# A change to a kernel

A Trainium2 kernel in raw Bass. Each change is traced through the code before it is run; then its result is given, and at the end why.

## The inputs

The reference program's inputs, by name, type and shape:

~~~text
L0_attn_a_x: float32 [16, 256, 128]
L0_attn_a_W_qkv: float32 [128, 6144]
L0_attn_a_W_out: float32 [1024, 128]
L0_attn_b_w_kv_down: float32 [128, 128]
L0_attn_b_w_kv_up: float32 [128, 2048]
L0_attn_b_w_q: float32 [128, 1024]
L0_attn_b_w_out: float32 [1024, 128]
L0_ffn_Wg: float32 [128, 8]
L0_ffn_bg: float32 [8]
L0_ffn_W1: float32 [8, 128, 256]
L0_ffn_b1: float32 [8, 256]
L0_ffn_W2: float32 [8, 256, 128]
L0_ffn_b2: float32 [8, 128]
L0_ffn_gamma: float32 [128]
L0_ffn_beta: float32 [128]
L1_attn_a_Wq: float32 [128, 128]
L1_attn_a_bq: float32 [128]
L1_attn_a_Wk: float32 [128, 128]
L1_attn_a_bk: float32 [128]
L1_attn_a_Wv: float32 [128, 128]
L1_attn_a_bv: float32 [128]
L1_attn_a_Wo: float32 [128, 128]
L1_attn_a_bo: float32 [128]
L1_attn_a_Whel: float32 [16, 64, 8]
L1_attn_a_bhel: float32 [16, 64]
L1_attn_b_Wv: float32 [128, 128]
L1_attn_b_Wo: float32 [128, 128]
L1_attn_b_Wg: float32 [16, 128]
L1_attn_b_Wb: float32 [16, 128]
L1_ffn_gate_w: float32 [8, 128]
L1_ffn_shared_gate: float32 [256, 128]
L1_ffn_shared_up: float32 [256, 128]
L1_ffn_shared_down: float32 [128, 256]
L1_ffn_r_gate: float32 [8, 256, 128]
L1_ffn_r_up: float32 [8, 256, 128]
L1_ffn_r_down: float32 [8, 128, 256]
~~~

## The kernel

This version passes the check below. Parts that the changes do not touch are left out, as marked.

~~~python
# ... lines 1 to 4 stand in the diff
BF16 = mybir.dt.bfloat16
I32 = mybir.dt.int32
ACT = mybir.ActivationFunctionType
ALU = mybir.AluOpType
AX = mybir.AxisListType
P = 128
BATCH = 16
SEQ = 256
TOK = BATCH * SEQ
TILES = TOK // P
HEADS = 16
PAIRS = HEADS // 2
STEPS = PAIRS * BATCH
TRI = 3 * P
EXPERTS = 8
CELLS = TILES * EXPERTS
U32 = mybir.dt.uint32
NEG = -3.0e38
def reached(eng, sem, count):
    if not isinstance(count, int) or count > 0:
        eng.wait_ge(sem, count)
# ... lines 26 to 50 left out
    def sb(self, name, shape, dt=F32):
        return self.ctx.enter_context(self.nc.sbuf_tensor(f"{self.name}_{name}", shape, dt))
    def bank(self, name, shape=(P, 512), dt=F32):
        return self.ctx.enter_context(self.nc.psum_tensor(f"{self.name}_{name}", list(shape), dt))
    def sem(self, name):
        s = self.nc.alloc_semaphore(f"{self.name}_{name}")
        self.sems.append(s)
        return s
# ... lines 59 to 67 left out
        def sb(name, shape, dt=F32):
            return ctx.enter_context(nc.sbuf_tensor(name, shape, dt))
        self.X = sb("X", [P, TILES, P])
        self.XN = sb("XN", [P, TILES, P])
        self.XNT = sb("XNT", [P, TOK])
        self.ident = sb("ident", [P, P])
        self.ident16 = sb("ident16", [P, P], BF16)
        self.future16 = sb("future16", [P, P], BF16)
class Routing:
    ROW = P + 1
    ROW2 = P + 2
    def __init__(self, nc, ctx):
        def sb(name, shape, dt=F32):
            return ctx.enter_context(nc.sbuf_tensor(name, shape, dt))
        self.tiles = TILES + EXPERTS - 1
        self.tiles2 = 2 * TILES + EXPERTS - 1
        self.ones = sb("rt_ones", [P, P])
        self.before = sb("rt_before", [P, P])
        self.same = sb("rt_same", [P, EXPERTS])
        self.earlier = sb("rt_earlier", [P, 2, CELLS])
# ... lines 88 to 90 left out
        self.token = sb("rt_token", [P, 2, TILES])
        self.slots = [nc.dram_tensor(f"rt_slots{i}", (self.tiles * P, self.ROW), F32).ap() for i in range(2)]
        self.slots2 = [nc.dram_tensor(f"rt_pairs{i}", (self.tiles2 * P, self.ROW2), F32).ap() for i in range(2)]
        self.back = nc.dram_tensor("rt_back", (2 * TOK + self.tiles2 * P, P), F32).ap()
def load_and_constants(nc, sh, rt, empty, x):
    with Phase(nc, "ld") as ph:
        loaded, zeroed, made = ph.sem("loaded"), ph.sem("zeroed"), ph.sem("made")
        filled, same_ok, spread, cut = (ph.sem(x) for x in ("filled", "same_ok", "spread", "cut"))
        with nc.Block() as block:
            @block.sync
            def _(sp):
                sp.dma_start(sh.X[:], x.rearrange("b (h p) c -> p (b h) c", p=P)).then_inc(loaded, 16)
                sp.wait_ge(loaded, 16)
            @block.gpsimd
            def _(pool):
                nc.gpsimd.memset(sh.ident[:], 0.0).then_inc(zeroed, 1)
# ... lines 107 to 116 left out
                nc.gpsimd.memset(rt.ones[:], 1.0).then_inc(filled, 1)
                nc.gpsimd.memset(rt.before[:], 1.0).then_inc(filled, 1)
# ... lines 119 to 140 left out
            def _(dve):
# ... lines 142 to 145 left out
                for c in range(2):
                    nc.vector.tensor_copy(rt.earlier[:, c, :].rearrange("p (t e) -> p t e", e=EXPERTS),
                                          rt.same[:].unsqueeze(1).broadcast_to([P, TILES, EXPERTS])).then_inc(spread, 1)
# ... lines 149 to 166 left out
def tile_statistics(nc, dve, st, src, stats):
    with dve.Fori(0, TILES // 8) as m:
        for i in range(8):
            t = 8 * m + i
            nc.vector.bn_stats(st[:, bass.ds(t, 1), :].rearrange("p a s -> p (a s)"),
                               src[:, bass.ds(t, 1), :].rearrange("p a c -> p (a c)")).then_inc(stats, 1)
    dve.wait_ge(stats, TILES)
def layernorm(nc, sh, name):
    G = TILES // 4
    with Phase(nc, name) as ph:
        st, mean, rstd, work = ph.sb("st", [P, TILES, 6]), ph.sb("mean", [P, TILES]), ph.sb("rstd", [P, TILES]), \
            ph.sb("work", [P, 7, TILES])
        turned = ph.bank("turned", (P, 4, 512))
        stats, chain, sqrt_in, sqrt_done = ph.sem("stats"), ph.sem("chain"), ph.sem("sqrt_in"), ph.sem("sqrt_done")
# ... lines 181 to 206 left out
def lookahead_attention(nc, sh, rt, empty, W_qkv, W_out):
    D = 64
    SCALE = D ** -0.5
    with Phase(nc, "aa") as ph:
# ... lines 211 to 229 left out
        look_mm, term_mm, score_mm, su_mm, turned, out_mm, y_mm = (
            ph.sem(x) for x in ("look_mm", "term_mm", "score_mm", "su_mm", "turned", "out_mm", "y_mm"))
        th_look_ok, th_su_ok, exp_ok, heads_ok = (ph.sem(x) for x in ("th_look_ok", "th_su_ok", "exp_ok", "heads_ok"))
        look_ok, term_ok, gated_ok, minus_ok, inv_ok, prob_ok, probT_ok, added = (
# ... lines 234 to 236 left out
        with nc.Block() as block:
# ... lines 238 to 430 left out
            def _(dve):
# ... lines 432 to 440 left out
                def gate(n, h):
# ... lines 442 to 496 left out
def latent_attention(nc, sh, hw, w_down, w_up, w_q, w_out):
    SCALE = 64 ** -0.5
    HD = HEADS * 64
    CHUNKS = TOK // 512
    with Phase(nc, "ab") as ph:
# ... lines 502 to 518 left out
        with nc.Block() as block:
            @block.sync
            def _(sp):
# ... lines 522 to 524 left out
                for p in turns(sp, PAIRS):
# ... lines 526 to 530 left out
                    sp.dma_start(wo[:], w_out[bass.ds(p * P, P), :]).then_inc(wo_in, 16)
                hw.load(sp, hel_zeroed, hel_loaded)
            @block.gpsimd
            def _(pool):
                def stage(n, k):
                    reached(pool, projected, 2 * (n - 1))
                    nc.gpsimd.tensor_copy(xs[:, k, :], latT[:, bass.ds((n % BATCH) * SEQ, SEQ)]).then_inc(staged, 1)
# ... lines 538 to 554 left out
                pool.wait_ge(lat_ok, CHUNKS)
                skewed(pool, STEPS, 2, body)
            @block.tensor
            def _(pe):
# ... lines 559 to 607 left out
                def output(n):
# ... lines 609 to 614 left out
                    ins.then_inc(y_mm, 1)
# ... lines 616 to 635 left out
                pe.wait_ge(lat_ok, CHUNKS)
                skewed(pe, STEPS, 3, body)
            @block.scalar
            def _(act):
                def keep(n, k, j):
                    act.wait_ge(projected, 2 * n + j + 1)
                    if j == 0:
                        reached(act, score_mm, 2 * n - 2)
                        nc.scalar.activation(qkv[:, k, 0:2, :].rearrange("p i s -> p (i s)"), proj[:, 0, :],
                                             ACT.Copy).then_inc(kept, 1)
                    else:
                        reached(act, out_mm, n - 1)
                        nc.scalar.activation(qkv[:, k, 2, :], proj[:, 1, 0:SEQ], ACT.Copy).then_inc(kept, 1)
                def exps(n, h):
                    act.wait_ge(low_ok, 2 * n + h + 1)
                    reached(act, turned, 2 * n + h - 1)
                    for t, (a, b) in enumerate(((0, P), (P, TRI))):
                        nc.scalar.activation(prob[:, h, a:b], ps_score[:, h, a:b], ACT.Exp, bias=low[:, h, t:t + 1],
                                             accum_out=total[:, h, t:t + 1]).then_inc(exp_ok, 1)
# ... lines 655 to 664 left out
                for c in range(CHUNKS):
                    act.wait_ge(lat_mm, c + 1)
                    nc.scalar.activation(latT[:, c * 512:(c + 1) * 512], proj[:, c % 2, :], ACT.Copy).then_inc(lat_ok, 1)
                skewed(act, STEPS, 1, body)
            @block.vector
            def _(dve):
# ... lines 671 to 676 left out
                def invert(n, h):
                    dve.wait_ge(exp_ok, 2 * (2 * n + h) + 2)
# ... lines 679 to 688 left out
                def add(n):
                    dve.wait_ge(y_mm, n + 1)
                    x = sh.X[:, bass.ds((n % BATCH) * 2, 2), :]
                    nc.vector.tensor_tensor(x, x, ps_out[:, 1, 0:SEQ].rearrange("p (t c) -> p t c", t=2),
                                            ALU.add).then_inc(added, 1)
# ... lines 694 to 697 left out
                    if o:
                        invert(n - 2, 1)
                    if a:
                        maximum(n - 1, 0)
                        maximum(n - 1, 1)
                    if o:
                        keep_turned(n - 2, 0)
                        keep_turned(n - 2, 1)
                    if a:
                        invert(n - 1, 0)
                    if y:
                        add(n - 3)
                skewed(dve, STEPS, 3, body)
# ... lines 711 to 722 stand in the diff
            "logit", "hit", "first", "second", "gate", "spot"))
        m1, m2, best, e = (ph.sb(x, [P, TILES]) for x in ("m1", "m2", "best", "e"))
        gateT = ph.sb("gateT", [E, TOK])
        amount = ph.sb("amount", [P, 2, P])
        padded = ph.sb("padded", [P, E], I32)
        prod = ph.sb("prod", [P, E, E])
        ends, base = ph.sb("ends", [P, E]), ph.sb("base", [P, E])
# ... lines 730 to 750 stand in the diff
        st, mean, rstd, work = ph.sb("st", [P, TILES, 6]), ph.sb("mean", [P, TILES]), ph.sb("rstd", [P, TILES]), \
# ... lines 752 to 757 stand in the diff
            @block.sync
            def _(sp):
# ... lines 760 to 798 stand in the diff
                    pool.wait_ge(home_ok, i + 1)
                    for j in range(lo, hi):
                        pool.wait_ge(y_ok, j + 1)
                        nc.gpsimd.indirect_dma_start(
# ... lines 803 to 812 stand in the diff
                for t in range(TILES):
# ... lines 814 to 849 stand in the diff
                        pe.wait_ge(arrived[part_of(j)], 16)
                    nc.tensor.transpose(ps_t[:, j % 2, 0:P], xin[:, j, 2:P + 2], sh.ident[:]).then_inc(x_mm, 1)
                def up(j):
                    owners[j] = nc.tensor.value_load(owner[0:1, j:j + 1], min_val=0, max_val=E - 1)
                    pe.wait_ge(x_ok, j + 1)
                    nc.tensor.matmul(ps_up[:, j % 2, 0:F], xT[:, j % 2, :],
                                     w1[:, bass.ds(owners[j], 1), :].rearrange("p a c -> p (a c)"),
                                     start=True, stop=True).then_inc(up_mm, 1)
                def turn_h(j):
                    pe.wait_ge(bias_ok, j + 1)
                    for i in range(2):
                        ins = nc.tensor.transpose(ps_h[:, j % 2, i * P:(i + 1) * P], hid[:, j % 2, i * P:(i + 1) * P],
                                                  sh.ident[:])
                    ins.then_inc(h_mm, 1)
                def lower(j):
                    pe.wait_ge(h_ok, j + 1)
                    reached(pe, y_ok, j - 1)
                    for i in range(2):
                        ins = nc.tensor.matmul(
                            ps_y[:, j % 2, 0:P], hidT[:, j % 2, i * P:(i + 1) * P],
# ... lines 870 to 878 stand in the diff
                    if 0 <= n - 3 < ROUTED:
                        turn_h(n - 3)
                    if 0 <= n - 4 < ROUTED:
                        lower(n - 4)
                    if 0 <= n - 1 < ROUTED:
                        up(n - 1)
# ... lines 885 to 903 stand in the diff
                    nc.scalar.activation(xT[:, j % 2, :], ps_t[:, j % 2, 0:P], ACT.Copy).then_inc(x_ok, 1)
                def relu(j):
                    act.wait_ge(h_mm, j + 1)
                    reached(act, y_mm, j - 1)
                    nc.scalar.activation(hidT[:, j % 2, :], ps_h[:, j % 2, 0:F], ACT.Relu).then_inc(h_ok, 1)
                for n in range(ROUTED + 3):
                    if n < ROUTED:
                        keep_x(n)
                    if 0 <= n - 3 < ROUTED:
                        relu(n - 3)
            @block.vector
            def _(dve):
                wide = [P, TILES, E]
                count = [0]
                def then(ins):
                    count[0] += 1
                    ins.then_inc(chain, 1)
                    dve.wait_ge(chain, count[0])
                def choose(onehot, top):
                    then(nc.vector.tensor_reduce(top[:], logit[:], AX.X, ALU.max))
                    then(nc.vector.tensor_tensor(hit[:], logit[:], top[:].unsqueeze(2).broadcast_to(wide), ALU.is_equal))
                    then(nc.vector.tensor_tensor(hit[:], hit[:], rt.prefer[:].unsqueeze(1).broadcast_to(wide), ALU.mult))
                    then(nc.vector.tensor_reduce(best[:], hit[:], AX.X, ALU.max))
                    then(nc.vector.tensor_tensor(onehot[:], hit[:], best[:].unsqueeze(2).broadcast_to(wide), ALU.is_equal))
                dve.wait_ge(wl, 48)
                dve.wait_ge(logit_mm, 1)
                then(nc.vector.tensor_tensor(logit[:], ps_t[:, 0, 0:CELLS].rearrange("p (t e) -> p t e", e=E),
                                             bgb[:].unsqueeze(1).broadcast_to(wide), ALU.add))
                choose(first, m1)
# ... lines 933 to 944 stand in the diff
                then(nc.vector.tensor_tensor(prod[:], padded[:].unsqueeze(1).broadcast_to([P, E, E]), rt.upto[:], ALU.mult))
                then(nc.vector.tensor_reduce(ends[:], prod[:], AX.X, ALU.add))
                then(nc.vector.tensor_tensor(base[:], ends[:], padded[:], ALU.subtract))
                then(nc.vector.tensor_tensor(spot[:], ps_t[:, 0, 0:CELLS].rearrange("p (t e) -> p t e", e=E),
                                             base[:].unsqueeze(1).broadcast_to(wide), ALU.add))
                then(nc.vector.tensor_tensor(logit[:], spot[:], first[:], ALU.mult))
                then(nc.vector.tensor_tensor(spot[:], spot[:], second[:], ALU.mult))
                then(nc.vector.tensor_reduce(place[:, 0, :], logit[:], AX.X, ALU.add))
                then(nc.vector.tensor_reduce(place[:, 1, :], spot[:], AX.X, ALU.add))
                nc.vector.tensor_copy(slot[:], place[:]).then_inc(slot_ok, 1)
                dve.wait_ge(weights_ok, 1)
                then(nc.vector.tensor_tensor(first[:], first[:], weight1.unsqueeze(2).broadcast_to(wide), ALU.mult))
# ... lines 957 to 971 stand in the diff
                    reached(dve, h_mm, j - 1)
                    nc.vector.tensor_tensor(hid[:, j % 2, :], ps_up[:, j % 2, 0:F],
                                            b1b[:, bass.ds(e_, 1), :].rearrange("p a c -> p (a c)"), ALU.add
                                            ).then_inc(bias_ok, 1)
                def keep_y(j):
                    dve.wait_ge(y_mm, j + 1)
# ... lines 978 to 996 stand in the diff
            def _(dve):
                dve.wait_ge(stats, TILES)
                row_statistics(nc, dve, st, mean, rstd, work, chain2, sqrt_in, sqrt_done)
                with dve.Fori(0, TILES // 8) as m:
                    for i in range(8):
                        t = 8 * m + i
                        a, x = (buf[:, bass.ds(t, 1), :].rearrange("p a c -> p (a c)") for buf in (acc, sh.X))
                        nc.vector.scalar_tensor_tensor(out=a, in0=a, scalar=mean[:, bass.ds(t, 1)], in1=gam[:],
                                                       op0=ALU.subtract, op1=ALU.mult).then_inc(centred, 1)
                    for i in range(8):
                        t = 8 * m + i
                        a, x = (buf[:, bass.ds(t, 1), :].rearrange("p a c -> p (a c)") for buf in (acc, sh.X))
# ... lines 1009 to 1015 left out
def routed_mixture(nc, sh, ew, rt, slots, name, gate_w):
    E, F = EXPERTS, 256
    CHUNKS = TOK // 512
    ROUTED = rt.tiles
    PARTS = ((0, 4), (4, 16), (16, ROUTED))
    with Phase(nc, name) as ph:
        wg = ph.sb("wg", [P, E])
        logit, hit, chosen, spot = (ph.sb(x, [P, TILES, E]) for x in ("logit", "hit", "chosen", "spot"))
        top, best, score, e = (ph.sb(x, [P, TILES]) for x in ("top", "best", "score", "e"))
        amount = ph.sb("amount", [P, 2, P])
# ... lines 1026 to 1029 left out
        slot = ph.sb("slot", [P, TILES], U32)
# ... lines 1031 to 1033 left out
        xr = ph.sb("xr", [P, TILES, rt.ROW])
        xin = ph.sb("xin", [P, ROUTED, rt.ROW])
# ... lines 1036 to 1038 left out
        ps_g, ps_u, ps_y, ps_t = (ph.bank(x, (P, 2, 512)) for x in ("ps_g", "ps_u", "ps_y", "ps_t"))
        (wl, logit_mm, chain, exp_in, exp_ok, chosen_ok, amount_mm, amount_ok, spot_mm, slot_ok, owner_ok, scaled,
         sent, up_mm, th_ok, gu_ok, hid_ok, down_mm, acc_ok) = (ph.sem(x) for x in (
             "wl", "logit_mm", "chain", "exp_in", "exp_ok", "chosen_ok", "amount_mm", "amount_ok", "spot_mm", "slot_ok",
             "owner_ok", "scaled", "sent", "up_mm", "th_ok", "gu_ok", "hid_ok", "down_mm", "acc_ok"))
        (home_ok, x_mm, x_ok, both_mm, rth_ok, rgu_ok, rhid_ok, h_mm, h_ok, y_mm, y_ok, summed) = (
            ph.sem(x) for x in ("home_ok", "x_mm", "x_ok", "both_mm", "rth_ok", "rgu_ok", "rhid_ok", "h_mm", "h_ok",
                                "y_mm", "y_ok", "summed"))
        returned = [ph.sem(f"returned{i}") for i in range(4)]
        marked = ph.sem("marked")
        arrived = [ph.sem(f"arrived{i}") for i in range(len(PARTS))]
        fetched = [ph.sem(f"fetched{i}") for i in range(4)]
        def part_of(j):
            return next(i for i, (lo, hi) in enumerate(PARTS) if lo <= j < hi)
        with nc.Block() as block:
            @block.sync
            def _(sp):
                with nc.allow_non_contiguous_dma("the router has a thousand weights"):
                    sp.dma_start(wg[:], gate_w.rearrange("e h -> h e")).then_inc(wl, 16)
                sp.wait_ge(sent, 16 * TILES)
                tiled = slots.rearrange("(j p) c -> p j c", p=P)
                for i, (lo, hi) in enumerate(PARTS):
                    sp.dma_start(xin[:, lo:hi, :], tiled[:, lo:hi, :]).then_inc(arrived[i], 16)
                for i in range(4):
                    sp.wait_ge(returned[i], 16 * len(range(i, ROUTED, 4)))
                back = rt.back[0:TOK, :].rearrange("(t p) c -> p t c", p=P)
                for i in range(4):
                    sp.dma_start(sh.XN[:, 8 * i:8 * i + 8, :], back[:, 8 * i:8 * i + 8, :]).then_inc(fetched[i], 16)
            @block.gpsimd
            def _(pool):
                nc.gpsimd.tensor_copy(xr[:, :, 0], rt.token[:, 0, :]).then_inc(marked, 1)
                pool.wait_ge(marked, 1)
                pool.wait_ge(slot_ok, 1)
                for t in range(TILES):
# ... lines 1073 to 1075 left out
                    ).then_inc(sent, 16)
                for i, (lo, hi) in enumerate(PARTS):
                    pool.wait_ge(arrived[i], 16)
                    nc.gpsimd.tensor_copy(home[:, lo:hi], xin[:, lo:hi, 0]).then_inc(home_ok, 1)
                    pool.wait_ge(home_ok, i + 1)
                    for j in range(lo, hi):
                        pool.wait_ge(y_ok, j + 1)
# ... lines 1083 to 1086 left out
            def _(pe):
                def up(c):
                    for j in range(2):
# ... lines 1090 to 1093 left out
                        ins.then_inc(up_mm, 1)
# ... lines 1095 to 1108 left out
                pe.wait_ge(chosen_ok, 1)
                cells = chosen[:].rearrange("p t e -> p (t e)")
# ... lines 1111 to 1113 left out
                ins.then_inc(amount_mm, 1)
                nc.tensor.matmul(ps_t[:, 0, 0:CELLS], rt.before[:], cells, start=True, stop=False)
                pe.wait_ge(amount_ok, 1)
# ... lines 1117 to 1121 left out
                ins.then_inc(spot_mm, 1)
# ... lines 1123 to 1127 left out
                def turn_x(j):
                    if j == PARTS[part_of(j)][0]:
                        pe.wait_ge(arrived[part_of(j)], 16)
                    nc.tensor.transpose(ps_t[:, j % 2, 0:P], xin[:, j, 1:P + 1], sh.ident[:]).then_inc(x_mm, 1)
                def both(j):
                    owners[j] = nc.tensor.value_load(owner[0:1, j:j + 1], min_val=0, max_val=E - 1)
                    pe.wait_ge(x_ok, j + 1)
# ... lines 1135 to 1140 left out
                def turn_h(j):
# ... lines 1142 to 1145 left out
                    ins.then_inc(h_mm, 1)
                def lower(j):
                    pe.wait_ge(h_ok, j + 1)
# ... lines 1149 to 1154 left out
                    ins.then_inc(y_mm, 1)
                pe.wait_ge(owner_ok, 1)
                pe.wait_ge(hid_ok, 2 * CHUNKS)
                pe.wait_ge(acc_ok, CHUNKS)
# ... lines 1159 to 1168 left out
            def _(act):
                act.wait_ge(exp_in, 1)
                nc.scalar.activation(e[:], top[:], ACT.Exp, scale=-1.0).then_inc(exp_ok, 1)
                act.wait_ge(amount_mm, 1)
                nc.scalar.activation(amount[:].rearrange("p a c -> p (a c)"), ps_t[:, 1, 0:2 * P],
                                     ACT.Copy).then_inc(amount_ok, 1)
                for c in range(CHUNKS):
                    for j in range(2):
                        act.wait_ge(up_mm, 2 * c + j + 1)
# ... lines 1178 to 1204 left out
            def _(dve):
                wide = [P, TILES, E]
                count = [0]
                def then(ins):
                    count[0] += 1
                    ins.then_inc(chain, 1)
                    dve.wait_ge(chain, count[0])
# ... lines 1212 to 1287 left out
        def sb(name):
            return ctx.enter_context(nc.sbuf_tensor(name, [P, 18, P], F32))
        self.gate, self.up, self.down = sb("gateT"), sb("upT"), sb("downT")
def load_experts(nc, sh, ew, shared_gate, shared_up, shared_down, r_gate, r_up, r_down):
    with Phase(nc, "ew") as ph:
# ... lines 1293 to 1295 left out
        loaded = [ph.sem(f"loaded{m}") for m in range(3)]
# ... lines 1297 to 1325 left out
        def sb(name, shape):
            return ctx.enter_context(nc.sbuf_tensor(f"hw_{name}", shape, F32))
# ... lines 1328 to 1331 left out
        self.bias = sb("bias", [P, PAIRS, 2])
# ... lines 1333 to 1362 left out
def helical_attention(nc, sh, hw):
    HD, HX = 8, 64
    TURNS = STEPS // 2
    UNITS = 4
# ... lines 1367 to 1370 left out
    with Phase(nc, "la") as ph:
        woT = ph.sb("woT", [P, P])
        bias, bob, bvb = hw.bias, hw.bob, hw.bvb
# ... lines 1374 to 1451 left out
        with Phase(nc, "lm") as ps:
            KINDS = 4
            GROUP = 4
# ... lines 1455 to 1490 left out
            GROUPS = BATCH // GROUP
            LANDED = 16 * 3 * MOVES // 2
            with nc.Block() as block:
# ... lines 1494 to 1524 left out
                def _(pool):
                    def values(o, k):
# ... lines 1527 to 1625 left out
                def _(act):
# ... lines 1627 to 1635 left out
                    def exps(a, u):
                        act.wait_ge(low_ok, UNITS * a + u + 1)
                        reached(act, turned, UNITS * (a - 1) + u + 1)
                        for c in range(2):
                            nc.scalar.activation(prob[:, u, c, :], ps_score[:, u, c * SEQ:(c + 1) * SEQ], ACT.Exp,
                                                 bias=low[:, u, c:c + 1]).then_inc(exp_ok, 1)
# ... lines 1642 to 1717 left out
        with Phase(nc, "lo") as ps:
# ... lines 1719 to 1721 left out
            log_ok, inv_ok, normed, y_mm, shifted, added, moved, moved_too = (ps.sem(x) for x in (
# ... lines 1723 to 1771 left out
def token_projection(nc, sh, name, src, w, bias):
    CH = TOK // 512
    with Phase(nc, name) as ps:
        bank, ps_y = ps.bank("bank", (P, 2, 512)), ps.bank("ps_y", (P, 2, 512))
        srcT = ps.sb("srcT", [P, 2, 512])
        turned, kept, y_mm, biased, added = (ps.sem(x) for x in ("turned", "kept", "y_mm", "biased", "added"))
# ... lines 1778 to 1810 left out
def delta_attention(nc, sh, Wv, Wo, Wg, Wb):
# ... lines 1812 to 1815 left out
    BLOCKS = SEQ // STEP
    QUARTERS = 4
    RUN = BLOCKS // QUARTERS
    CHUNK = 8
    CHUNKS = BLOCKS // CHUNK
    WIDE = BATCH * HD
    CH = TOK // 512
    with Phase(nc, "da") as ph:
        betaT, vT = (ph.sb(x, [P, TOK + SLOT]) for x in ("betaT", "vT"))
        gateT = ph.sb("gateT", [P, TOK])
# ... lines 1826 to 1935 left out
        with Phase(nc, "dr") as ps:
            by_block = [t.rearrange("p (b n i) -> p b n i", b=BATCH, i=STEP) for t in (
                rT[:], betaT[:, 1:TOK + 1], vT[:, 1:TOK + 1], sh.XN[:].rearrange("p t c -> p (t c)"))]
            keys, writes, v_next, values = by_block
# ... lines 1940 to 1959 left out
            FIRST = (0, 3, 5)
            def later(q, j):
                lo = FIRST[j]
# ... lines 1963 to 2100 left out
        with Phase(nc, "do") as ps:
            bank = ps.bank("bank", (P, 2, 512))
            y_mm, added = (ps.sem(x) for x in ("y_mm", "added"))
# ... lines 2104 to 2132 left out
        sh = Shared(nc, ctx)
        rt = Routing(nc, ctx)
# ... lines 2135 to 2173 left out
~~~

## The check

Each version is built for the chip and then run in the instruction-level simulator with its race detector on. The run must end, and the outputs must be finite and agree with the reference within bounds. A version can fail by a data race, a semaphore race, a deadlock, NaN or inf, wrong values, a read of memory that it has not written, or a refusal by the build. The simulator fills memory that was never written with NaN and refuses most reads of bytes that still belong to an earlier tile.

## Change 1, to the kernel above

~~~diff
--- before.py
+++ after.py
@@ -1,4 +1,5 @@
 from contextlib import ExitStack
+import itertools
 import concourse.bass as bass
 from concourse import mybir
 F32 = mybir.dt.float32
@@ -711,12 +712,23 @@
 def top2_mixture(nc, sh, rt, slots, name, Wg, bg, W1, b1, W2, b2, gamma, beta):
     E, F = EXPERTS, 256
     CHUNKS = TOK // 512
-    ROUTED = rt.tiles2
+    DENSE = 12
+    SENT = TILES - DENSE
+    UNITS = DENSE // 4 * E
+    RING = 8
+    GROUPS = DENSE // 4
+    BIASED = [(c, 0) for c in range(GROUPS, CHUNKS)] + [(c, E * c + 9) for c in range(GROUPS)]
+    WHEN = list(itertools.accumulate((least for c, least in BIASED), lambda a, least: max(a + 1, least), initial=10))[1:]
+    ROUTED = 2 * SENT + E - 1
     PARTS = ((0, 4), (4, 20), (20, ROUTED))
     with Phase(nc, name) as ph:
         wg = ph.sb("wg", [P, E])
         bgb = ph.sb("bgb", [P, E])
         w1, b1b = ph.sb("w1", [P, E, F]), ph.sb("b1b", [P, E, F])
+        b1T = ph.sb("b1T", [P, E, 2])
+        hT = ph.sb("hT", [P, 2, 2, 512])
+        ring = ph.sb("ring", [P, RING, 4, P])
+        weight = ph.sb("weight", [P, 2, TILES])
         w2, b2s = ph.sb("w2", [P, E, 2, P]), ph.sb("b2s", [E, P])
         gam, bet = ph.sb("gam", [P, P]), ph.sb("bet", [P, P])
         logit, hit, first, second, gate, spot = (ph.sb(x, [P, TILES, E]) for x in (
@@ -730,21 +742,22 @@
         place, slot = ph.sb("place", [P, 2, TILES]), ph.sb("slot", [P, 2, TILES], U32)
         past, passed = ph.sb("past", [1, ROUTED, E]), ph.sb("passed", [1, ROUTED])
         owner = ph.sb("owner", [1, ROUTED], I32)
-        xr = ph.sb("xr", [P, 2, TILES, rt.ROW2])
+        xr = ph.sb("xr", [P, 2, SENT, rt.ROW2])
         xin = ph.sb("xin", [P, ROUTED, rt.ROW2])
         home = ph.sb("home", [P, ROUTED], U32)
         xT, hid, hidT, yout = ph.sb("xT", [P, 2, P]), ph.sb("hid", [P, 2, F]), ph.sb("hidT", [P, 2, F]), \
             ph.sb("yout", [P, 4, P])
-        weight1, weight2 = xr[:, 0, :, 1], xr[:, 1, :, 1]
+        weight1, weight2 = weight[:, 0, :], weight[:, 1, :]
         acc = sh.XN
-        both = xin[:].rearrange("p j c -> p (j c)")[:, 0:2 * TOK].rearrange("p (k t c) -> p k t c", k=2, c=P)
+        both = xin[:].rearrange("p j c -> p (j c)")[:, 0:2 * SENT * P].rearrange("p (k t c) -> p k t c", k=2, c=P)
         ps_t, ps_up, ps_h, ps_y = (ph.bank(x, (P, 2, 512)) for x in ("ps_t", "ps_up", "ps_h", "ps_y"))
         (loaded, wl, logit_mm, chain, exp_in, exp_ok, gate_ok, gateT_mm, gateT_ok, b2_mm, b2_ok, copied, marked, chosen_ok,
          amount_mm, amount_ok, spot_mm, weights_ok, slot_ok, owner_ok, sent, home_ok, x_mm, x_ok, up_mm, bias_ok, h_mm,
-         h_ok, y_mm, y_ok, paired, added) = (ph.sem(x) for x in (
+         h_ok, y_mm, y_ok, paired, added, w1_in, w2_in, dense_h, dense_relu, dense_y, dense_kept, summed_up) = (ph.sem(x) for x in (
              "loaded", "wl", "logit_mm", "chain", "exp_in", "exp_ok", "gate_ok", "gateT_mm", "gateT_ok", "b2_mm", "b2_ok",
              "copied", "marked", "chosen_ok", "amount_mm", "amount_ok", "spot_mm", "weights_ok", "slot_ok", "owner_ok",
-             "sent", "home_ok", "x_mm", "x_ok", "up_mm", "bias_ok", "h_mm", "h_ok", "y_mm", "y_ok", "paired", "added"))
+             "sent", "home_ok", "x_mm", "x_ok", "up_mm", "bias_ok", "h_mm", "h_ok", "y_mm", "y_ok", "paired", "added", "w1_in",
+             "w2_in", "dense_h", "dense_relu", "dense_y", "dense_kept", "summed_up"))
         arrived = [ph.sem(f"arrived{i}") for i in range(len(PARTS))]
         returned = [ph.sem(f"returned{i}") for i in range(4)]
         fetched = [ph.sem(f"fetched{i}") for i in range(4)]
@@ -752,6 +765,7 @@
             ph.sb("work", [P, 7, TILES])
         stats, chain2, sqrt_in, sqrt_done, centred, shifted, summed = (ph.sem(x) for x in (
             "stats", "chain2", "sqrt_in", "sqrt_done", "centred", "shifted", "summed"))
+        FETCHES = [(DENSE + SENT * i // 4, DENSE + SENT * (i + 1) // 4) for i in range(4)]
         def part_of(j):
             return next(i for i, (lo, hi) in enumerate(PARTS) if lo <= j < hi)
         with nc.Block() as block:
@@ -760,39 +774,40 @@
                 sp.dma_start(wg[:], Wg).then_inc(wl, 16)
                 sp.dma_start(bgb[:], bg.partition_broadcast(P)).then_inc(wl, 16)
                 sp.dma_start(b2s[:], b2).then_inc(wl, 16)
-                sp.dma_start(w1[:], W1.rearrange("e d f -> d e f")).then_inc(loaded, 16)
-                sp.dma_start(w2[:], W2.rearrange("e (j f) d -> f e j d", j=2)).then_inc(loaded, 16)
+                sp.dma_start(w1[:], W1.rearrange("e d f -> d e f")).then_inc(w1_in, 16)
+                with nc.allow_non_contiguous_dma("the biases are two thousand values"):
+                    sp.dma_start(b1T[:], b1.rearrange("e (j f) -> f e j", j=2)).then_inc(w1_in, 16)
+                sp.dma_start(w2[:], W2.rearrange("e (j f) d -> f e j d", j=2)).then_inc(w2_in, 16)
                 sp.dma_start(b1b[:].rearrange("p e f -> p (e f)"), b1.rearrange("e f -> (e f)").partition_broadcast(P)
                              ).then_inc(loaded, 16)
                 sp.dma_start(gam[:], gamma.partition_broadcast(P)).then_inc(loaded, 16)
                 sp.dma_start(bet[:], beta.partition_broadcast(P)).then_inc(loaded, 16)
-                sp.wait_ge(sent, 32 * TILES)
+                sp.wait_ge(sent, 32 * SENT)
                 tiled = slots.rearrange("(j p) c -> p j c", p=P)
                 for i, (lo, hi) in enumerate(PARTS):
                     sp.dma_start(xin[:, lo:hi, :], tiled[:, lo:hi, :]).then_inc(arrived[i], 16)
                 for i in range(4):
                     sp.wait_ge(returned[i], 16 * len(range(i, ROUTED, 4)))
                 back = rt.back[0:2 * TOK, :].rearrange("(k t p) c -> p k t c", p=P, k=2)
-                for i in range(4):
+                for i, (lo, hi) in enumerate(FETCHES):
                     for k in range(2):
-                        sp.dma_start(both[:, k, 8 * i:8 * i + 8, :], back[:, k, 8 * i:8 * i + 8, :]
-                                     ).then_inc(fetched[i], 16)
+                        sp.dma_start(both[:, k, lo - DENSE:hi - DENSE, :], back[:, k, lo:hi, :]).then_inc(fetched[i], 16)
             @block.gpsimd
             def _(pool):
-                nc.gpsimd.tensor_copy(xr[:, :, :, 0], rt.token[:]).then_inc(marked, 1)
+                nc.gpsimd.tensor_copy(xr[:, :, :, 0], rt.token[:, :, DENSE:TILES]).then_inc(marked, 1)
                 pool.wait_ge(marked, 1)
+                pool.wait_ge(loaded, 48)
+                for c in range(CHUNKS):
+                    x = sh.X[:, 4 * c:4 * c + 4, :]
+                    nc.gpsimd.tensor_tensor(x, x, bet[:].unsqueeze(1).broadcast_to([P, 4, P]), ALU.add).then_inc(shifted, 1)
                 pool.wait_ge(weights_ok, 1)
                 pool.wait_ge(slot_ok, 1)
                 for k in range(2):
-                    for t in range(TILES):
-                        pool.wait_ge(copied, CHUNKS * k + t // 4 + 1)
+                    for t in range(SENT):
+                        pool.wait_ge(copied, SENT // 4 * k + t // 4 + 1)
                         nc.gpsimd.indirect_dma_start(
-                            slots, bass.IndirectOffsetOnAxis(ap=slot[:, k, t:t + 1], axis=0), xr[:, k, t, :], None
-                        ).then_inc(sent, 16)
-                pool.wait_ge(loaded, 80)
-                for c in range(CHUNKS):
-                    x = sh.X[:, 4 * c:4 * c + 4, :]
-                    nc.gpsimd.tensor_tensor(x, x, bet[:].unsqueeze(1).broadcast_to([P, 4, P]), ALU.add).then_inc(shifted, 1)
+                            slots, bass.IndirectOffsetOnAxis(ap=slot[:, k, DENSE + t:DENSE + t + 1], axis=0),
+                            xr[:, k, t, :], None).then_inc(sent, 16)
                 for i, (lo, hi) in enumerate(PARTS):
                     pool.wait_ge(arrived[i], 16)
                     nc.gpsimd.tensor_copy(home[:, lo:hi], xin[:, lo:hi, 0]).then_inc(home_ok, 1)
@@ -803,10 +818,10 @@
                             rt.back, bass.IndirectOffsetOnAxis(ap=home[:, j:j + 1], axis=0), yout[:, j % 4, :], None
                         ).then_inc(returned[j % 4], 16)
                 pool.wait_ge(shifted, CHUNKS)
-                for i in range(4):
+                for i, (lo, hi) in enumerate(FETCHES):
                     pool.wait_ge(fetched[i], 32)
-                    a = both[:, 0, 8 * i:8 * i + 8, :]
-                    nc.gpsimd.tensor_tensor(a, a, both[:, 1, 8 * i:8 * i + 8, :], ALU.add).then_inc(paired, 1)
+                    a = both[:, 0, lo - DENSE:hi - DENSE, :]
+                    nc.gpsimd.tensor_tensor(a, a, both[:, 1, lo - DENSE:hi - DENSE, :], ALU.add).then_inc(paired, 1)
             @block.tensor
             def _(pe):
                 pe.wait_ge(wl, 48)
@@ -814,36 +829,70 @@
                     ins = nc.tensor.matmul(ps_t[:, 0, t * E:(t + 1) * E], sh.XNT[:, t * P:(t + 1) * P], wg[:],
                                            start=True, stop=True)
                 ins.then_inc(logit_mm, 1)
-                pe.wait_ge(chosen_ok, 1)
                 cells = hit[:].rearrange("p t e -> p (t e)")
-                for c in range(2):
-                    ins = nc.tensor.matmul(ps_t[:, 1, c * P:(c + 1) * P], cells[:, c * P:(c + 1) * P], rt.ones[:],
-                                           start=True, stop=True)
-                ins.then_inc(amount_mm, 1)
-                nc.tensor.matmul(ps_t[:, 0, 0:CELLS], rt.before[:], cells, start=True, stop=False)
-                pe.wait_ge(amount_ok, 1)
-                for c in range(2):
-                    nc.tensor.matmul(ps_t[:, 0, 0:CELLS], amount[:, c, :], rt.earlier[:, c, :], start=False, stop=c == 1)
-                for c in range(2):
-                    ins = nc.tensor.matmul(ps_t[:, 1, 256:256 + E], amount[:, c, :], rt.same[:], start=c == 0,
-                                           stop=c == 1)
-                ins.then_inc(spot_mm, 1)
-                pe.wait_ge(slot_ok, 1)
-                pe.wait_ge(gate_ok, 1)
-                for c in range(CHUNKS + 1):
-                    if c < CHUNKS:
-                        reached(pe, gateT_ok, c)
-                        for i in range(4):
-                            ins = nc.tensor.transpose(ps_t[0:E, 0, i * P:(i + 1) * P], gate[:, 4 * c + i, :], sh.ident[:])
-                        ins.then_inc(gateT_mm, 1)
-                    if c > 0:
-                        pe.wait_ge(gateT_ok, c)
-                        reached(pe, b2_ok, c - 1)
-                        for i in range(4):
-                            t = 4 * (c - 1) + i
-                            ins = nc.tensor.matmul(ps_t[:, 1, i * P:(i + 1) * P], gateT[:, t * P:(t + 1) * P], b2s[:],
-                                                   start=True, stop=True)
-                        ins.then_inc(b2_mm, 1)
+                def amounts():
+                    pe.wait_ge(chosen_ok, 1)
+                    for c in range(2):
+                        ins = nc.tensor.matmul(ps_t[:, 1, c * P:(c + 1) * P], cells[:, c * P:(c + 1) * P], rt.ones[:],
+                                               start=True, stop=True)
+                    ins.then_inc(amount_mm, 1)
+                    nc.tensor.matmul(ps_t[:, 0, 0:CELLS], rt.before[:], cells, start=True, stop=False)
+                def spots():
+                    pe.wait_ge(amount_ok, 1)
+                    for c in range(2):
+                        nc.tensor.matmul(ps_t[:, 0, 0:CELLS], amount[:, c, :], rt.earlier[:, c, :], start=False, stop=c == 1)
+                    for c in range(2):
+                        ins = nc.tensor.matmul(ps_t[:, 1, 256:256 + E], amount[:, c, :], rt.same[:], start=c == 0,
+                                               stop=c == 1)
+                    ins.then_inc(spot_mm, 1)
+                def turn_gates(n):
+                    if n == 0:
+                        pe.wait_ge(slot_ok, 1)
+                        pe.wait_ge(gate_ok, 1)
+                    reached(pe, gateT_ok, n)
+                    for i in range(4):
+                        ins = nc.tensor.transpose(ps_t[0:E, 0, i * P:(i + 1) * P], gate[:, 4 * BIASED[n][0] + i, :],
+                                                  sh.ident[:])
+                    ins.then_inc(gateT_mm, 1)
+                def last_bias(n):
+                    pe.wait_ge(gateT_ok, n + 1)
+                    reached(pe, b2_ok, n)
+                    for i in range(4):
+                        t = 4 * BIASED[n][0] + i
+                        ins = nc.tensor.matmul(ps_t[:, 1, i * P:(i + 1) * P], gateT[:, t * P:(t + 1) * P], b2s[:],
+                                               start=True, stop=True)
+                    ins.then_inc(b2_mm, 1)
+                def dense_up(u):
+                    g, ex = u // E, u % E
+                    reached(pe, dense_relu, 2 * (u - 1))
+                    for i, ps in enumerate((ps_up, ps_h)):
+                        nc.tensor.matmul(ps[:, u % 2, :], w1[:, ex, i * P:(i + 1) * P], sh.XNT[:, g * 512:(g + 1) * 512],
+                                         start=True, stop=True).then_inc(dense_h, 1)
+                def dense_lower(u):
+                    ex = u % E
+                    pe.wait_ge(dense_relu, 2 * u + 2)
+                    reached(pe, dense_kept, u - 1)
+                    for i in range(4):
+                        for q in range(2):
+                            ins = nc.tensor.matmul(ps_y[:, u % 2, i * P:(i + 1) * P], hT[:, u % 2, q, i * P:(i + 1) * P],
+                                                   w2[:, ex, q, :], start=q == 0, stop=q == 1)
+                    ins.then_inc(dense_y, 1)
+                pe.wait_ge(w1_in, 32)
+                for u in range(max(UNITS, WHEN[-1]) + 1):
+                    if u < UNITS:
+                        dense_up(u)
+                    if u == 1:
+                        pe.wait_ge(w2_in, 16)
+                    if 0 < u <= UNITS:
+                        dense_lower(u - 1)
+                    if u == 3:
+                        amounts()
+                    if u == 4:
+                        spots()
+                    if u + 1 in WHEN:
+                        turn_gates(WHEN.index(u + 1))
+                    if u in WHEN:
+                        last_bias(WHEN.index(u))
                 owners = {}
                 def turn_x(j):
                     if j == PARTS[part_of(j)][0]:
@@ -870,9 +919,9 @@
                             w2[:, bass.ds(owners[j], 1), i, :].rearrange("p a c -> p (a c)"),
                             start=i == 0, stop=i == 1)
                     ins.then_inc(y_mm, 1)
-                pe.wait_ge(loaded, 80)
                 pe.wait_ge(owner_ok, 1)
                 pe.wait_ge(b2_ok, CHUNKS)
+                pe.wait_ge(dense_kept, UNITS)
                 for n in range(ROUTED + 4):
                     if n < ROUTED:
                         turn_x(n)
@@ -885,19 +934,40 @@
             @block.scalar
             def _(act):
                 def copy_rows(k):
-                    for c in range(CHUNKS):
-                        nc.scalar.activation(xr[:, k, 4 * c:4 * c + 4, 2:P + 2], sh.XN[:, 4 * c:4 * c + 4, :], ACT.Copy
+                    for c in range(SENT // 4):
+                        t = DENSE + 4 * c
+                        nc.scalar.activation(xr[:, k, 4 * c:4 * c + 4, 2:P + 2], sh.XN[:, t:t + 4, :], ACT.Copy
                                              ).then_inc(copied, 1)
+                def dense_hidden(u):
+                    for i, ps in enumerate((ps_up, ps_h)):
+                        act.wait_ge(dense_h, 2 * u + i + 1)
+                        reached(act, dense_y, u - 1)
+                        nc.scalar.activation(hT[:, u % 2, i, :], ps[:, u % 2, :], ACT.Relu, bias=b1T[:, u % E, i:i + 1]
+                                             ).then_inc(dense_relu, 1)
+                def dense_keep(u):
+                    act.wait_ge(dense_y, u + 1)
+                    reached(act, summed_up, 4 * (u - RING + 1))
+                    nc.scalar.activation(ring[:, u % RING].rearrange("p t c -> p (t c)"), ps_y[:, u % 2, :], ACT.Copy
+                                         ).then_inc(dense_kept, 1)
                 copy_rows(0)
-                act.wait_ge(exp_in, 1)
-                nc.scalar.activation(e[:], m2[:], ACT.Exp).then_inc(exp_ok, 1)
-                act.wait_ge(amount_mm, 1)
-                nc.scalar.activation(amount[:].rearrange("p a c -> p (a c)"), ps_t[:, 1, 0:2 * P],
-                                     ACT.Copy).then_inc(amount_ok, 1)
                 copy_rows(1)
-                for c in range(CHUNKS):
-                    act.wait_ge(gateT_mm, c + 1)
-                    nc.scalar.activation(gateT[:, c * 512:(c + 1) * 512], ps_t[0:E, 0, :], ACT.Copy).then_inc(gateT_ok, 1)
+                act.wait_ge(w1_in, 32)
+                for u in range(max(UNITS, WHEN[-1]) + 1):
+                    if u == 3:
+                        act.wait_ge(exp_in, 1)
+                        nc.scalar.activation(e[:], m2[:], ACT.Exp).then_inc(exp_ok, 1)
+                    if u < UNITS:
+                        dense_hidden(u)
+                    if 0 < u <= UNITS:
+                        dense_keep(u - 1)
+                    if u == 3:
+                        act.wait_ge(amount_mm, 1)
+                        nc.scalar.activation(amount[:].rearrange("p a c -> p (a c)"), ps_t[:, 1, 0:2 * P],
+                                             ACT.Copy).then_inc(amount_ok, 1)
+                    if u + 1 in WHEN:
+                        c = BIASED[WHEN.index(u + 1)][0]
+                        act.wait_ge(gateT_mm, WHEN.index(u + 1) + 1)
+                        nc.scalar.activation(gateT[:, c * 512:(c + 1) * 512], ps_t[0:E, 0, :], ACT.Copy).then_inc(gateT_ok, 1)
                 def keep_x(j):
                     act.wait_ge(x_mm, j + 1)
                     reached(act, up_mm, j - 1)
@@ -933,12 +1003,14 @@
                 then(nc.vector.scalar_tensor_tensor(out=logit[:], in0=first[:], scalar=NEG, in1=logit[:], op0=ALU.mult,
                                                     op1=ALU.add))
                 choose(second, m2)
-                nc.vector.tensor_tensor(hit[:], first[:], second[:], ALU.add).then_inc(chosen_ok, 1)
+                then(nc.vector.tensor_tensor(hit[:], first[:], second[:], ALU.add))
+                nc.vector.memset(hit[:, 0:DENSE, :], 0.0).then_inc(chosen_ok, 1)
                 nc.vector.tensor_tensor(m2[:], m2[:], m1[:], ALU.subtract).then_inc(exp_in, 1)
                 dve.wait_ge(exp_ok, 1)
                 then(nc.vector.tensor_scalar(m1[:], e[:], 1.0, None, ALU.add))
                 then(nc.vector.reciprocal(weight1, m1[:]))
-                nc.vector.tensor_tensor(weight2, e[:], weight1, ALU.mult).then_inc(weights_ok, 1)
+                then(nc.vector.tensor_tensor(weight2, e[:], weight1, ALU.mult))
+                nc.vector.tensor_copy(xr[:, :, :, 1], weight[:, :, DENSE:TILES]).then_inc(weights_ok, 1)
                 dve.wait_ge(spot_mm, 1)
                 then(nc.vector.tensor_scalar(padded[:], ps_t[:, 1, 256:256 + E], float(P - 1), None, ALU.add))
                 then(nc.vector.tensor_scalar(padded[:], padded[:], -P, None, ALU.bitwise_and))
@@ -957,15 +1029,36 @@
                 then(nc.vector.tensor_tensor(second[:], second[:], weight2.unsqueeze(2).broadcast_to(wide), ALU.mult))
                 nc.vector.tensor_tensor(gate[:], first[:], second[:], ALU.add).then_inc(gate_ok, 1)
                 then(nc.vector.tensor_tensor(past[:], ends[0:1, :].unsqueeze(1).broadcast_to([1, ROUTED, E]),
-                                             rt.start[0:1, :].unsqueeze(2).broadcast_to([1, ROUTED, E]), ALU.is_le))
+                                             rt.start[0:1, 0:ROUTED].unsqueeze(2).broadcast_to([1, ROUTED, E]), ALU.is_le))
                 then(nc.vector.tensor_reduce(passed[:], past[:], AX.X, ALU.add))
                 nc.vector.tensor_scalar(owner[:], passed[:], float(E - 1), None, ALU.min).then_inc(owner_ok, 1)
                 dve.wait_ge(owner_ok, 1)
-                dve.wait_ge(copied, 2 * CHUNKS)
-                for c in range(CHUNKS):
-                    dve.wait_ge(b2_mm, c + 1)
+                dve.wait_ge(gate_ok, 1)
+                dve.wait_ge(copied, 2 * (SENT // 4))
+                def combine(u):
+                    g, ex = u // E, u % E
+                    dve.wait_ge(dense_kept, u + 1)
+                    for i in range(4):
+                        t = 4 * g + i
+                        reached(dve, summed_up, 4 * (u - 1) + i + 1 if ex else 0)
+                        nc.vector.scalar_tensor_tensor(out=acc[:, t, :], in0=ring[:, u % RING, i, :],
+                                                       scalar=gate[:, t, ex:ex + 1], in1=acc[:, t, :], op0=ALU.mult,
+                                                       op1=ALU.add).then_inc(summed_up, 1)
+                def add_last_bias(n):
+                    c = BIASED[n][0]
+                    dve.wait_ge(b2_mm, n + 1)
+                    if c < GROUPS:
+                        dve.wait_ge(summed_up, 4 * E * (c + 1))
                     nc.vector.tensor_tensor(acc[:, 4 * c:4 * c + 4, :], acc[:, 4 * c:4 * c + 4, :],
                                             ps_t[:, 1, :].rearrange("p (t c) -> p t c", t=4), ALU.add).then_inc(b2_ok, 1)
+                for u in range(max(UNITS, WHEN[-1] - 1)):
+                    if u < UNITS:
+                        combine(u)
+                    if u + 2 in WHEN:
+                        add_last_bias(WHEN.index(u + 2))
+                dve.wait_ge(b2_ok, CHUNKS)
+                for t in range(DENSE):
+                    nc.vector.bn_stats(st[:, t, :], acc[:, t, :]).then_inc(stats, 1)
                 def bias(j):
                     e_ = nc.vector.value_load(owner[0:1, j:j + 1], min_val=0, max_val=E - 1)
                     dve.wait_ge(up_mm, j + 1)
@@ -978,19 +1071,18 @@
                     reached(dve, returned[j % 4], 16 * (j // 4))
                     nc.vector.tensor_scalar(yout[:, j % 4, :], ps_y[:, j % 2, 0:P], xin[:, j, 1:2], None, ALU.mult
                                             ).then_inc(y_ok, 1)
-                dve.wait_ge(loaded, 80)
+                dve.wait_ge(loaded, 48)
                 for n in range(ROUTED + 4):
                     if 0 <= n - 4 < ROUTED:
                         keep_y(n - 4)
                     if 0 <= n - 1 < ROUTED:
                         bias(n - 1)
-                dve.wait_ge(b2_ok, CHUNKS)
-                for i in range(4):
+                for i, (lo, hi) in enumerate(FETCHES):
                     dve.wait_ge(paired, i + 1)
-                    a = acc[:, 8 * i:8 * i + 8, :]
-                    nc.vector.tensor_tensor(a, a, both[:, 0, 8 * i:8 * i + 8, :], ALU.add).then_inc(added, 1)
+                    a = acc[:, lo:hi, :]
+                    nc.vector.tensor_tensor(a, a, both[:, 0, lo - DENSE:hi - DENSE, :], ALU.add).then_inc(added, 1)
                     dve.wait_ge(added, i + 1)
-                    for t in range(8 * i, 8 * i + 8):
+                    for t in range(lo, hi):
                         nc.vector.bn_stats(st[:, t, :], acc[:, t, :]).then_inc(stats, 1)
         with nc.Block() as block:
             @block.vector
~~~

### Trace

**Step 1. Inventory, in diff order.**
- Import `itertools`.
- Constants: DENSE=12, SENT=20, UNITS=24, RING=8, GROUPS=3, `BIASED`, `WHEN`; ROUTED 71 to 47; last part (20,47).
- New SBUF: `b1T`, `hT`, `ring`, `weight`. `xr` and `xin` shrink; `weight1`/`weight2` move to `weight`; `both` covers 5120 elements.
- Seven semaphores; `FETCHES`.
- SP: loads split over `w1_in` (32), `w2_in` (16), `loaded` (48); `sent` 32*SENT; fetches by `FETCHES`.
- Pool: marks 20 tiles, adds `bet` earlier, sends 40 tiles, new pair ranges.
- PE: `amounts`, `spots`, `turn_gates`, `last_bias`, `dense_up`, `dense_lower` interleaved; waits before routing changed.
- ACT: shorter copies, `dense_hidden`, `dense_keep`, moved exp, amount and gateT work.
- DVE: `hit` zeroed for 12 tiles, weights copied into `xr`, `combine`, `add_last_bias`, early `bn_stats`, new final ranges.

**Step 2. Schedule constants.** `BIASED` is (3,0),(4,0),(5,0),(6,0),(7,0),(0,9),(1,17),(2,25). Accumulating `max(a + 1, least)` from 10 and dropping the initial gives WHEN = 11,12,13,14,15,16,17,25. All eight chunks appear once, with distinct values. PE and ACT run u=0..25. DVE runs `max(24, 24)`, so u=0..23, and `u + 2 in WHEN` hits at 9..15 and 23: eight additions.

**Step 3. Space.** `b1T` 64, `hT` 8192, `ring` 16384 and `weight` 256 bytes add 24896. `xr` falls from 33280 to 20800 and `xin` from 36920 to 24440, saving 24960; `past`, `passed`, `owner` and `home` save more. The total goes down. PSUM keeps its four tensors of two banks.

**Step 4. Loads.** Does each consumer wait for its bytes? PE waits `w1_in` 32 before the first `w1` read and `w2_in` 16 at u=1 before `dense_lower(0)`; ACT waits `w1_in` 32 before `b1T`. `b2s` stays under `wl` 48. Pool and DVE wait `loaded` 48, the full sum of three DMAs, so an early engine increment cannot satisfy it; the Trainium skill's DMA page says only the full count means landed. `b1T` takes [128,8,2] from "f e j", with half j matching `w1` columns `i * P` and `w2` index j.

**Step 5. Sent rows.** A row has three writers. Pool's column 0 is behind `marked`, from `rt.token[:, :, 12:32]`, shape [P,2,20]. DVE's column 1 is copied from `weight` after chained writes of both halves, on `weights_ok`. ACT's columns 2.. increment `copied` 5 times per k, and the send waits `5*k + t//4 + 1`: 1 at first, 10 last. The offset column is `DENSE + t`. Forty sends give 640 = 32*20. All bytes are covered.

**Step 6. Counting.** The add to `hit` is in `then`, and the memset of tiles 0..11 carries `chosen_ok`, so PE sees both. Only sent tiles count: 5120 pairs, at most 40+7=47 tiles after padding, equal to ROUTED. `first` and `second` stay whole, so `gate` is valid for dense tiles. Dense slots are computed but never used. `rt.start[0:1, 0:ROUTED]` narrows a row used at 71 before.

**Step 7. Dense PSUM and hT.** `dense_up(u)` waits `dense_relu` 2*(u-1). For u=2 that is 2, both reads of unit 0; for u=23 it is 44, units 0..21, whose bank is reused. Each output is 512 fp32, one bank. ACT waits `dense_h` 2u+i+1, and `dense_y` u-1 before overwriting `hT[:, u % 2]`, last read by unit u-2. `dense_lower(u)` waits `dense_relu` 2u+2, and `dense_kept` u-1 frees its `ps_y` bank. Inside that bank the groups are sequential, q=0 then q=1; a later start clears bits, not finished data. Operands are [f,128 tokens] and [f,128], giving token rows.

**Step 8. Ring.** Can `dense_keep(8)` overwrite unit 0 too soon? It waits `summed_up` 4*(8-8+1)=4, all four reads of unit 0. Unit 23 waits 64, units 0..15; slot 7 last held unit 15. `combine(u)` waits `dense_kept` u+1. For ex>0 it waits 4*(u-1)+i+1, precisely the previous write of that `acc` tile; for ex=0 the tile is untouched XN. `gate_ok` is waited beforehand. ACT copies XN only from tile 12, while `copied` 10 guards the later DVE writes there.

**Step 9. Shared ps_t banks.** `amounts` starts after `chosen_ok`, with logits already read. Bank 0's group stays open across `dense_up(4)` and `dense_lower(3)`, which use other tensors, so no start clears its bits. `spots` writes bank 1 after `amount_ok`. `turn_gates(0)` waits `slot_ok`, behind DVE's chained reads of both banks. Thereafter bank 0 waits `gateT_ok` n and bank 1 waits `b2_ok` n. ACT on bank 0 beside PE on bank 1 does not collide.

**Step 10. Could the four queues lock?** At u=3 ACT waits `exp_in`, which DVE reaches without ACT; then `exp_ok`, `dense_hidden(3)`, `dense_keep(2)` and `amount_mm`. PE issues `dense_up(3)` and `dense_lower(2)` before `amounts`. Its `spots` at u=4 needs `amount_ok`, issued at ACT u=3. DVE then reaches `gate_ok`, needed by PE at u=10. ACT's first ring stall at u=9 needs `combine(0)`, already enabled by `spot_mm`.

Middle: DVE u=9 waits `b2_mm` 1 from PE u=11. PE there needs `dense_kept` 9 and `gateT_ok` 1; ACT u=10 needs `summed_up` 8, complete after combine(1). DVE u=15 waits `b2_mm` 7 from PE u=17, whose `b2_ok` 6 came at DVE u=14. End: ACT u=24 takes `gateT_mm` 8; PE u=25 has `b2_ok` 7 from DVE u=15; DVE u=23 then finishes. Every edge points backwards, so no cycle forms.

**Step 11. Bias on dense chunks.** c=0 at DVE u=14 waits `summed_up` 32, c=1 at u=15 waits 64, c=2 at u=23 waits 96; each count exists by that trip. Thus the in-place addition follows the last sum.

**Step 12. Entry to routing.** PE's `b2_ok` 8 and `dense_kept` 24 cover `ps_t` and `ps_y`; `dense_relu` 48 was already waited in `dense_lower(23)`, covering `ps_up` and `ps_h`. The removed `loaded` wait on PE left `w1` and `w2` to Step 4's waits. DVE keeps `loaded` 48 for `b1b`.

**Step 13. Return.** FETCHES is (12,17),(17,22),(22,27),(27,32). `both` ends at 5120 of 6110 elements, written after all `returned` counts. Pool waits `fetched[i]` 32; DVE waits `paired`. Statistics are 12 after `b2_ok` 8 plus 20, equal to TILES. Pool's early `bet` addition touches only `sh.X`; the printed first block has no other reader of it.

**Step 14. Weighing.** No fault was found. The riskiest access is the write of `ring[:, u % RING]` against DVE's reads; `reached(act, summed_up, 4 * (u - RING + 1))` closes it. Next is the `ps_t` interleaving, closed by `gateT_ok` and `b2_ok`. Remaining doubt lies in unseen builder checks and the initial empty slot rows, written in omitted lines. The forecast is a pass.

Verdict before the run: it passes the check (chance of passing: 88 in 100).

### Result

The version passed the check. It also gave the right result on a Trainium2 chip.

## Why change 1 passed

A near version failed with a data race:

~~~text
RaceCondition: Single-core race (core 0)
READ(XN) without proper synchronization with prior op WRITE(XN) which is DVE instruction #2810, but this READ is only synchronized with DVE instructions through #2809.
[cut]
~~~

From that version to this one:

~~~diff
--- before.py
+++ after.py
@@ -1048,4 +1048,6 @@
                     c = BIASED[n][0]
                     dve.wait_ge(b2_mm, n + 1)
+                    if c < GROUPS:
+                        dve.wait_ge(summed_up, 4 * E * (c + 1))
                     nc.vector.tensor_tensor(acc[:, 4 * c:4 * c + 4, :], acc[:, 4 * c:4 * c + 4, :],
                                             ps_t[:, 1, :].rearrange("p (t c) -> p t c", t=4), ALU.add).then_inc(b2_ok, 1)
@@ -1053,6 +1055,4 @@
                     if u < UNITS:
                         combine(u)
-                    if u == UNITS - 1:
-                        dve.wait_ge(summed_up, 4 * UNITS)
                     if u + 2 in WHEN:
                         add_last_bias(WHEN.index(u + 2))
~~~

The weakest place is `add_last_bias` for the dense chunks: it reads and rewrites `acc` (XN) tiles that DVE's own `combine` has just written. Chunk 1 is met at u=15, WHEN value 17. `combine(15)` writes tiles 4..7 and raises `summed_up` to 64, but its own last wait is 4*14+4 = 60. The line `dve.wait_ge(summed_up, 4 * E * (c + 1))` asks for 64 and so covers all four writes.

The near version lacked that line and waited for 96 only at `u == UNITS - 1`. That covered chunk 2 at u=23. Chunk 0 at u=14 was covered by combine(14)'s waits, which reach 56, above the 32 needed. Chunk 1 had neither. The message reports a READ(XN) unordered with DVE write #2810 and synchronized only through #2809. The pair is likely chunk 1's bias add and the first write of `combine(15)`; the message names no source line.

The deciding rule, that program order on DVE does not order a read after a write, comes from the message. The Trainium skill's VectorE page agrees: its DRAIN does not make a same-engine read-after-write safe.

The trace in hindsight. The forecast was right. Step 11 decided it: c=0 waits 32 at u=14, c=1 waits 64 at u=15, c=2 waits 96 at u=23, and these recount correctly. It did not single out c=1 as the only chunk that neither `combine`'s waits nor a last-trip wait would cover, and Step 14 ranked the `ring` reuse as riskiest instead. The space sums (24896 added, 24960 saved), WHEN, FETCHES, the ring waits and the queue order in Step 10 recount correctly. Step 14's doubts, unseen builder checks and the initial empty slot rows, rested on omitted lines; the passing run settles them for this build and input.

To carry over. When accumulation and a later in-place add share a buffer on VectorE, compute for each chunk the highest semaphore count already waited and compare it with the count of the last write to that chunk; a wait on the final trip does not protect a chunk finished earlier.
